# A change to a kernel

A Trainium2 kernel in raw Bass. Each change is traced through the code before it is run; then its result is given, and at the end why.

## The inputs

From the reference program:

~~~python
kernel_name = 'mk_xattn_ffn_d2_seqx_r4_04dcb5'
~~~

The reference program's inputs, by name, type and shape:

~~~text
x: float32 [1, 2048, 256]
ctx_768: float32 [1, 1601, 192]
L0_xattn_Wq: float32 [256, 512]
L0_xattn_Wk: float32 [192, 512]
L0_xattn_Wv: float32 [192, 512]
L0_xattn_Wo: float32 [512, 256]
L0_xattn_bo: float32 [256]
L0_ffn_W_exp: float32 [256, 1024]
L0_ffn_b_exp: float32 [1024]
L0_ffn_up_weights: float32 [10, 512, 2, 2]
L0_ffn_up_bias: float32 [1024]
L0_ffn_down_weights: float32 [10, 512, 2, 2]
L0_ffn_W_con: float32 [1024, 256]
L0_ffn_b_con: float32 [256]
L0_ffn_down_bias: float32 [256]
L1_xattn_Wq: float32 [256, 512]
L1_xattn_Wk: float32 [192, 512]
L1_xattn_Wv: float32 [192, 512]
L1_xattn_Wout: float32 [512, 256]
L1_xattn_bout: float32 [256]
L1_ffn_wqkv: float32 [2, 256, 1536]
L1_ffn_q_scale: float32 [2, 64]
L1_ffn_k_scale: float32 [2, 64]
L1_ffn_wo: float32 [2, 512, 256]
L1_ffn_ln_g: float32 [2, 256]
L1_ffn_ln_b: float32 [2, 256]
L1_ffn_w1: float32 [2, 256, 1364]
L1_ffn_b1: float32 [2, 1364]
L1_ffn_w2: float32 [2, 682, 256]
L1_ffn_b2: float32 [2, 256]
~~~

## The kernel

This version passes the check below. Parts that the changes do not touch are left out, as marked.

~~~python
import numpy as np
import concourse.bass as bass
from concourse import mybir
from contextlib import ExitStack
F32 = mybir.dt.float32
F32R = mybir.dt.float32r
BF16 = mybir.dt.bfloat16
ALU = mybir.AluOpType
ACT = mybir.ActivationFunctionType
AX = mybir.AxisListType
P = 128
NQ = 2048
D = 256
DT = D // P
NC_ = 1601
DC = 192
HEADS, DH = 8, 64
INNER = HEADS * DH
PAIRS = HEADS // 2
CH = 512
NCH = NQ // CH
LATE = NCH - 1
KT = -(-NC_ // P)
# ... lines 24 to 26 left out
HT0 = HID0 // P
# ... lines 28 to 38 left out
class Scope:
    def __init__(self, nc, tag):
        self.nc, self.tag, self.stack, self.sems = nc, tag, ExitStack(), []
# ... lines 42 to 48 left out
    def sb(self, name, shape, dt=F32):
        return self.stack.enter_context(self.nc.sbuf_tensor(f"{self.tag}_{name}", shape, dt))
    def over(self, name, at, shape, dt):
        return self.nc.alloc_sbuf_tensor_at(f"{self.tag}_{name}", shape, dt, offset=at)
    def ps(self, name, shape, dt=F32):
        return self.stack.enter_context(self.nc.psum_tensor(f"{self.tag}_{name}", shape, dt))
    def sem(self, name):
        self.sems.append(self.nc.alloc_semaphore(f"{self.tag}_{name}"))
        return self.sems[-1]
    def block(self):
        return self.stack.enter_context(self.nc.Block())
class Norm:
    def __init__(self, s, src, dst, ones_mean, eps, banks, source_ready=None):
        self.src, self.dst, self.ones_mean, self.eps, self.banks = src, dst, ones_mean, eps, banks
        self.source_ready = source_ready
        self.sq = s.sb("sq", [P, 2, DT, CH])
        self.std = s.sb("std", [P, 2, CH])
        self.rstd = s.sb("rstd", [P, 2, CH])
        self.mean_ps = s.ps("mean", [P, banks, CH])
        self.var_ps = s.ps("var", [P, banks, CH])
        self.mean_done = s.sem("mean_done")
        self.centred = s.sem("centred")
        self.squared = s.sem("squared")
        self.var_done = s.sem("var_done")
        self.std_done = s.sem("std_done")
        self.rstd_done = s.sem("rstd_done")
        self.normed = s.sem("normed")
# ... lines 76 to 82 stand in the diff
            pe.wait_ge(self.centred, c - self.banks + 1)
        for k in range(DT):
            last = pe.matmul(self.mean_ps[:, c % self.banks, :], self.ones_mean[:, :], self.src[:, k, self.chunk(c)],
                             start=k == 0, stop=k == DT - 1)
        last.then_inc(self.mean_done, 1)
    def variance(self, pe, c):
        pe.wait_ge(self.squared, c + 1)
        if c >= self.banks:
            pe.wait_ge(self.std_done, c - self.banks + 1)
        for k in range(DT):
            last = pe.matmul(self.var_ps[:, c % self.banks, :], self.ones_mean[:, :], self.sq[:, c % 2, k, :],
                             start=k == 0, stop=k == DT - 1)
        last.then_inc(self.var_done, 1)
    def centre(self, dve, c):
        dve.wait_ge(self.mean_done, c + 1)
        b = c % self.banks
        dve.tensor_tensor(self.dst[:, :, self.chunk(c)], self.src[:, :, self.chunk(c)],
                          self.mean_ps[:, b:b + 1, :].broadcast_to([P, DT, CH]), ALU.subtract).then_inc(self.centred, 1)
    def square(self, act, c):
        act.wait_ge(self.centred, c + 1)
        if c >= 2:
            act.wait_ge(self.var_done, c - 1)
        act.activation(self.sq[:, c % 2, :, :], self.dst[:, :, self.chunk(c)], ACT.Square).then_inc(self.squared, 1)
    def root(self, act, c):
        act.wait_ge(self.var_done, c + 1)
        if c >= 2:
            act.wait_ge(self.rstd_done, c - 1)
        act.activation(self.std[:, c % 2, :], self.var_ps[:, c % self.banks, :], ACT.Sqrt,
                       bias=self.eps[:, 0:1]).then_inc(self.std_done, 1)
    def invert(self, dve, c):
        dve.wait_ge(self.std_done, c + 1)
        if c >= 2:
            dve.wait_ge(self.normed, c - 1)
        dve.reciprocal(self.rstd[:, c % 2, :], self.std[:, c % 2, :]).then_inc(self.rstd_done, 1)
    def scale(self, pool, c):
        pool.wait_ge(self.rstd_done, c + 1)
        pool.wait_ge(self.squared, c + 1)
        part = self.dst[:, :, self.chunk(c)]
# ... lines 121 to 125 left out
def load_attention_weights(eng, done, w, wv_sb, wq, wk, wv):
    for dst, src in ((w[:, :, 0, :], wk), (wv_sb, wv)):
        eng.dma_start(dst[:, 0, :], src[0:P, :]).then_inc(done, 16)
        for h in range(2):
            eng.dma_start(dst[h * DH:(h + 1) * DH, 1, :], src[P:DC, :]).then_inc(done, 16)
# ... lines 131 to 142 left out
class Fold:
    def __init__(self, s):
        self.exp_u = s.sb("exp_u", [P, HT0, WD])
        self.within_t = s.sb("within_t", [P, HT0, P])
# ... lines 147 to 153 stand in the diff
    up_w, down_w = a["L0_ffn_up_weights"], a["L0_ffn_down_weights"]
    TX = NQ // P
    with Scope(nc, "load") as s:
# ... lines 157 to 170 left out
        c_in, w_in, exp_in, bias_in, hot_in, pairs_in, last_in, kept_in = [
            s.sem(n) for n in ("c_in", "w_in", "exp_in", "bias_in", "hot_in", "pairs_in", "last_in", "kept_in")]
# ... lines 173 to 182 left out
        norm = Norm(s, resid, hn, ones_mean, eps, 1, (taken, lambda c: DT * (c + 1)))
# ... lines 184 to 189 left out
        def _(sp):
            slow = dict(allow_slow_non_contiguous=True)
# ... lines 192 to 202 left out
                sp.dma_start(last_pairs[:, d, :, :], w[SPREAD].rearrange("k i j -> k (i j)").unsqueeze(0).broadcast_to([P, HT0 * P // 2, 4])).then_inc(last_in, 16)
            load_attention_weights(sp, w_in, *weights)
# ... lines 205 to 215 stand in the diff
                pool.wait_ge(norm.normed, d + 2)
# ... lines 217 to 221 left out
                for j in range(2):
                    rows = slice(j * P // 2, (j + 1) * P // 2)
                    pool.tensor_tensor(out[rows], factors[rows, :, :, :, j], before[rows], ALU.mult).then_inc(whole, 1)
                    pool.wait_ge(whole, 2 * d + j + 1)
            pool.memset(ident[:, :], 0.0).then_inc(ident_zero, 1)
            pool.memset(ones_mean[:, :], 1.0 / D).then_inc(consts, 1)
            pool.memset(ones64[:, :], 1.0).then_inc(consts, 1)
            pool.memset(eps[:, :], EPS).then_inc(consts, 1)
# ... lines 230 to 238 left out
        def _(pe):
            def turn(n):
                src, k, rows, tiles = groups[n]
# ... lines 242 to 339 left out
        def _(dve):
# ... lines 341 to 356 left out
            for n, (src, k, rows, tiles) in enumerate(groups):
# ... lines 358 to 360 left out
                dve.tensor_copy(dst[0:rows, k, t0:t0 + toks],
                                tp[0:rows, n % 4, :, :].rearrange("p j q -> p (j q)")[:, 0:toks]).then_inc(taken, 1)
# ... lines 363 to 374 left out
CHUNKS = PAIRS * NCH
STEPS = CHUNKS * KT
# ... lines 377 to 386 left out
DIVIDE_AT = 12
# ... lines 388 to 394 stand in the diff
    maxima = lambda g: [("max", g, qt, j) for j in range(4) for qt in range(4)]
    def group(g):
        p, u = divmod(g - 1, NCH)
        keys = units(p + 1, u) if p + 1 < PAIRS else []
# ... lines 399 to 414 left out
    norm = lambda kind: [(kind, 0, 0, 0)]
# ... lines 416 to 443 left out
    for n in range(STEPS + 2):
# ... lines 445 to 461 left out
        if g and g < CHUNKS:
            if t == SUMS_AFTER:
                out.append(("sums", g - 1, 0, 0))
            if t == DIVIDE_AT:
                out.append(("divide", g - 1, 0, 0))
    queries = [op for op in out if op[0] == "project" and op[2] >= 4 and op[1] * NCH + op[2] - 4 > 1]
    for op in queries:
# ... lines 469 to 473 left out
        if out[at - 1][0] == "invert":
# ... lines 475 to 482 stand in the diff
        k_hi = [s.sb(f"k_hi{b}", [P, KEYW], F32R) for b in range(2)]
# ... lines 484 to 498 left out
        st = s.ps("st", [P, 2, 2, CH])
        av = s.ps("av", [P, CH])
        ring = s.ps("ring", [P, RINGS, CH])
        consts_set = s.sem("consts_set")
        v_made, v_copied = s.sem("v_made"), s.sem("v_copied")
        ring_full, ring_read, sums_copied = s.sem("ring_full"), s.sem("ring_read"), s.sem("sums_copied")
        cast, k_copied, kd_made, kd_halved, kd_done = s.sem("cast"), s.sem("k_copied"), s.sem("kd_made"), s.sem("kd_halved"), s.sem("kd_done")
        topped, turned, shift_in = s.sem("topped"), s.sem("turned"), s.sem("shift_in")
        scored, exped, weighed, summed = s.sem("scored"), s.sem("exped"), s.sem("weighed"), s.sem("summed")
# ... lines 508 to 514 stand in the diff
        late = slice(LATE * CH, NQ)
# ... lines 516 to 519 left out
        units = {op[1:]: n for n, op in enumerate(op for op in order if op[0] == "project")}
# ... lines 521 to 548 left out
        def k_block(u):
# ... lines 550 to 561 stand in the diff
                                     negmax_t[4 * h:4 * h + 4, g % 2, :].bitcast(F32)).then_inc(shift_in, 16)
                if kind == "divide":
# ... lines 564 to 575 stand in the diff
        def _(pool):
            pool.memset(shift[:, :, :].bitcast(F32), 0.0).then_inc(consts_set, 1)
            pool.memset(ones_r[:, :].bitcast(F32), 1.0).then_inc(consts_set, 1)
            for op in order:
                kind, n, u, _ = op
                if kind == "scores":
                    g, t = divmod(n, KT)
                    if t == 0 or n >= STEPS - KT + LAST_ADDED:
                        continue
                    rows = key_rows(t)
                    pool.wait_ge(exped, n + 1)
                    if t == 1:
                        if g == 0:
                            pool.wait_ge(var_done, 1)
                        if g >= 2:
                            pool.wait_ge(ring_full, slots[("sums", g - 2, 0, 0)] + 1)
# ... lines 592 to 595 left out
                    pool.tensor_tensor(psum_p[0:rows, g % 2, :, :], probs[0:rows, n % PBUFS, :, :], a[0:rows],
                                       ALU.add).then_inc(summed, 1)
                if kind == "scale":
                    pool.wait_ge(rstd_done, 4)
                    pool.wait_ge(squared, 1)
                    part = hn[:, :, late]
                    pool.tensor_tensor(part, part, std.broadcast_to([P, DT, CH]), ALU.mult).then_inc(normed, 1)
# ... lines 603 to 608 left out
                if kind == "divide":
# ... lines 610 to 614 left out
                    if g >= 2:
                        pool.wait_ge(o_stored[g % 2], 16 * (g // 2))
                    pool.tensor_tensor(o_sb[:, g % 2, :], av_sb[:, g % 2, :], s_sb[:, g % 2, :], ALU.mult).then_inc(outed, 1)
        @block.scalar
        def _(act):
            for op in order:
                kind, p, u, t = op
                if kind == "project":
                    r = slots[op]
                    act.wait_ge(ring_full, r + 1)
                    if u < 4:
# ... lines 626 to 630 left out
                        act.activation(k_hi[p % 2][:, k_block(u)], ring[:, r % RINGS, 0:m], ACT.Copy).then_inc(cast, 1)
# ... lines 632 to 671 left out
        def _(dve):
            for op in order:
                kind, p, u, t = op
                if kind == "split":
                    r = slots[("project", p, u, 0)]
                    bank = ring[:, r % RINGS, :]
                    dve.wait_ge(cast, units[(p, u, 0)] + 1)
# ... lines 679 to 723 left out
                if kind == "centre":
                    dve.wait_ge(mean_done, 1)
                    dve.tensor_tensor(hn[:, :, late], resid[:, :, late], av[:, :].unsqueeze(1).broadcast_to([P, DT, CH]),
                                      ALU.subtract).then_inc(centred, 1)
                if kind == "recip":
# ... lines 729 to 734 stand in the diff
                    part = s_sb[:, g % 2, i * P:(i + 1) * P]
# ... lines 736 to 742 stand in the diff
                    pe.wait_ge(*slot_reads[r - RINGS])
            for op in order:
                kind, p, u, t = op
                r = slots.get(op)
                if kind in ("mean", "variance"):
                    if kind == "variance":
                        pe.wait_ge(squared, 1)
                    for k in range(DT):
                        rows = resid[:, k, late] if kind == "mean" else psum_p[:, 0, k, :]
                        last = pe.matmul(av[:, :], ones_mean[:, :], rows, start=k == 0, stop=k == DT - 1)
                    last.then_inc(mean_done if kind == "mean" else var_done, 1)
# ... lines 754 to 783 left out
                if kind == "max":
# ... lines 785 to 787 left out
                    if needed > in_place:
                        in_place = needed
                        pe.wait_ge(cast, needed)
# ... lines 791 to 795 left out
                if kind == "turn":
# ... lines 797 to 802 stand in the diff
                    pair = g // NCH
                    b = pair % 2
                    rows, keys = key_rows(kt), slice(kt * P, kt * P + key_rows(kt))
# ... lines 806 to 811 left out
                    if n >= 2:
                        pe.wait_ge(exped, n - 1)
                    terms = [(kd_hi[b], q_hi[g % QBUFS]), (kd_lo[b], q_hi[g % QBUFS]), (kd_hi[b], q_lo[g % QBUFS])]
                    for i, (a, x) in enumerate(terms):
                        for h in range(2):
# ... lines 817 to 822 stand in the diff
                            last = pe.matmul(st[0:rows, n % 2, h, :], ones_r[halves[h], :], shift[halves[h], g % 2, :],
                                             start=False, stop=True, skip_group_check=True)
                    last.then_inc(scored, 1)
                if kind == "values":
                    n = p
                    g, kt = divmod(n, KT)
                    rows, pair = key_rows(kt), g // NCH
                    pe.wait_ge(exped, n + 1)
# ... lines 831 to 839 left out
                if kind == "tilesum":
                    r = slots[("sums", CHUNKS - 1, 0, 0)]
                    rows = key_rows(p % KT)
# ... lines 843 to 845 left out
                    for h in range(2):
                        pe.matmul(ring[halves[h], r % RINGS, :], ones64[0:rows, :], probs[0:rows, p % PBUFS, h, :],
                                  start=begins, stop=False)
                if kind == "sums":
                    final = p == CHUNKS - 1
# ... lines 851 to 853 left out
                    for h in range(2):
                        last = pe.matmul(ring[halves[h], r % RINGS, :], ones64[:, :], psum_p[:, p % 2, h, :],
# ... lines 856 to 929 stand in the diff
                norm.square(act, c)
# ... lines 931 to 966 stand in the diff
        UPS = HT0 * (STAGES - WITHIN)
# ... lines 968 to 979 left out
        def factors(item):
# ... lines 981 to 983 left out
            own, other = (side, side), ((side, 1 - side) if d == 0 else (1 - side, side))
# ... lines 985 to 1003 stand in the diff
                    k, half = divmod(n, 2)
                    if n >= 2:
                        pe.wait_ge(act_freed, n - 1)
                    pe.wait_ge(combined, UPS if half else UPS - 4)
                    for j in range(4):
                        t = 4 * half + j
                        last = pe.transpose(ring[:, n % 2, j * P:(j + 1) * P], exp_t[:, t, k * P:(k + 1) * P], ident[:, :])
                    last.then_inc(ring_full, 1)
            def apply_down(n):
# ... lines 1013 to 1015 left out
                for j in range(2):
# ... lines 1017 to 1037 stand in the diff
                apply_down(n)
        @block.scalar
        def _(act):
            act.dma_start(con[0][:, :, :], a["L0_ffn_W_con"].rearrange("(t p) d -> p t d", p=P)).then_inc(con_in, 16)
            def keep(st, d, tiles=range(HT0)):
                for t in tiles:
                    item = (d, st, t)
                    m = number[item]
                    if m >= 4:
                        act.wait_ge(combined, m - 3)
                    if m == UPS:
                        act.wait_ge(con_in, 16)
                    if done_before(item):
                        act.wait_ge(combined, done_before(item))
                    wd = D if d else WD
                    act.activation(tmp[:, m % 4, 0:wd], source(item)[0][:, t, :], ACT.Copy, scale=factors(item)[0]).then_inc(kept, 1)
# ... lines 1054 to 1080 stand in the diff
        def _(dve):
            def combine(st, d, tiles=range(HT0)):
                for t in tiles:
                    item = (d, st, t)
                    m = number[item]
                    src, dst = source(item)
                    wd = D if d else WD
                    other = t ^ (1 << (st - WITHIN))
                    if m == UPS:
                        dve.wait_ge(con_in, 16)
                    dve.wait_ge(kept, m + 1)
                    if done_before(item):
                        dve.wait_ge(combined, done_before(item))
                    dve.scalar_tensor_tensor(dst[:, t, :], src[:, other, :], factors(item)[1], tmp[:, m % 4, 0:wd],
# ... lines 1095 to 1127 stand in the diff
            norm.scale_all(pool)
def butterfly_ffn_phase(nc, hn, w_up, b_up, w_down, b_out, resid, ones_mean, eps, *next_weights):
    STAGED = 4
    with Scope(nc, "ffn0") as s:
# ... lines 1132 to 1138 left out
        ps = s.ps("ps", [P, 2, CH])
        made = s.sem("made")
        gelued = s.sem("gelued")
        out_done = s.sem("out_done")
        added = s.sem("added")
# ... lines 1144 to 1146 left out
        norm = Norm(s, resid, hn, ones_mean, eps, 1, (added, lambda c: DT * (c + 1)))
# ... lines 1148 to 1154 left out
        def _(pe):
            def up(c):
                pe.wait_ge(x_split, c + 1)
                for j in range(HT0):
# ... lines 1159 to 1169 left out
                    last.then_inc(made, 1)
            def down(c):
                for m in range(DT):
# ... lines 1173 to 1175 left out
                    if n >= 2:
                        pe.wait_ge(added, n - 1)
# ... lines 1178 to 1193 left out
        def _(act):
            for n in range(NCH * HT0):
                c, j = divmod(n, HT0)
                act.wait_ge(made, n + 1)
                if n >= STAGED:
                    act.wait_ge(g_split, n - STAGED + 1)
                act.activation(gel[:, n % STAGED, :], hid[:, n % 4, :], ACT.Gelu, bias=b_up[:, j:j + 1]).then_inc(gelued, 1)
# ... lines 1201 to 1207 left out
        def _(dve):
            count = 0
            def split(dst, at, src, done):
                nonlocal count
                count += 1
                dve.tensor_copy(dst[0][at], src).then_inc(leading, 1)
                dve.wait_ge(leading, count)
                dve.tensor_tensor(dst[1][at], src, dst[0][at].bitcast(F32), ALU.subtract).then_inc(done, 1)
            def split_x(c):
                if c >= 2:
                    dve.wait_ge(made, (c - 1) * HT0)
                split(x, (slice(None), c % 2), hn[:, :, c * CH:(c + 1) * CH], x_split)
            def add(n):
                c, m = divmod(n, DT)
                dve.wait_ge(out_done, n + 1)
                part = resid[:, m, c * CH:(c + 1) * CH]
                dve.scalar_tensor_tensor(part, ps[:, m, :], b_out[:, m:m + 1], part, ALU.add, ALU.add).then_inc(added, 1)
# ... lines 1225 to 1228 left out
            for c in range(NCH + 1):
                if c + 1 < NCH:
                    split_x(c + 1)
                for j in range(HT0):
# ... lines 1233 to 1238 left out
                    if c == 0 and j in (3, 6):
                        half = (slice(None), slice(j // 6 * HT0 // 2, (j // 6 + 1) * HT0 // 2))
                        split(down_w, half, w_down[half], w_split)
# ... lines 1242 to 1251 stand in the diff
UNITS = 2 * PAIRS
# ... lines 1253 to 1274 left out
def layers_phase(nc, tag, a, wqkv, y, y_mid, resid, resid_at, resid_dram, cst, ident, ones_mean, eps):
    with Scope(nc, tag) as s:
        PB = 4
        wo = s.sb("wo", [P, PAIRS, D])
# ... lines 1279 to 1290 left out
        norm = sq[:, 0, :]
# ... lines 1292 to 1305 left out
        hn = s.over("hn", hn_at, [P, DT, CH], F32)
# ... lines 1307 to 1311 left out
        banks = s.ps("banks", [P, 4, CH])
# ... lines 1313 to 1316 left out
        sem = s.sem
# ... lines 1318 to 1322 left out
        exped, o_copied = sem("exped"), sem("o_copied")
# ... lines 1324 to 1354 left out
                sem, count = {"P": (squared, UNITS), "V": (v_copied, WPC), "B": (qk_done, UNITS)}[kind]
# ... lines 1356 to 1500 left out
            def mean(c, l):
                pe.wait_ge(mid_done, DT * (c + 1))
                back_free(pe, c, 0)
                for k in range(DT):
                    last = pe.matmul(back[:, 0, :], ones_mean[:, :], y_mid[:, k, toks(c, l, k)], start=k == 0, stop=k == DT - 1)
                last.then_inc(back_full, 1)
            def variance(c):
                pe.wait_ge(hsquared, c + 1)
                back_free(pe, c, 1)
                for k in range(DT):
                    last = pe.matmul(back[:, 1, :], ones_mean[:, :], gel[:, k, :], start=k == 0, stop=k == DT - 1)
                last.then_inc(back_full, 1)
# ... lines 1513 to 1826 left out
    for st in range(SPREAD):
# ... lines 1828 to 1830 left out
    def __init__(self, s, a, cst, y, y_mid, wqkv):
        self.a, self.cst, self.y, self.y_mid, self.wqkv = a, cst, y, y_mid, wqkv
        self.sel_t = s.sb("sel_t", [P, UNITS, P])
        self.loaded, self.sel_in, self.qkv_in, self.converted = [s.sem(n) for n in ("loaded", "sel_in", "qkv_in", "converted")]
        self.sel_done = s.sem("sel_done")
    def load(self, sp):
        sp.dma_start(self.sel_t[:, :, :], self.a["c_sel_t"]).then_inc(self.sel_in, 16)
        sp.dma_start(self.cst["low"][:, :], self.a["c_low"]).then_inc(self.loaded, 16)
        for i, n in enumerate(("mask", "mask_first")):
            sp.dma_start(self.cst[n][:, :], self.a["c_masks"][:, i, :]).then_inc(self.loaded, 16)
        sp.dma_start(self.cst["sel"][:, :, :], self.a["c_sel"]).then_inc(self.loaded, 16)
        sp.dma_start(self.wqkv[2][:, :, :], self.a["L1_ffn_wqkv"][0].rearrange("(k p) n -> p k n", p=P)).then_inc(self.qkv_in, 16)
        sp.dma_start(self.cst["table"][:, :, :], self.cst["tables"][:, :, 0:CH]).then_inc(self.loaded, 16)
        scales = self.cst["scales"]
        for l in range(LAYERS):
            for i, n in enumerate(("L1_ffn_q_scale", "L1_ffn_k_scale")):
                sv = self.a[n][l].rearrange("(p a) -> p a", a=1)
                for r in (0, DH):
                    sp.dma_start(scales[r:r + DH, l, i, 0:1], sv).then_inc(self.loaded, 16)
                    sp.dma_start(scales[r:r + DH // 2, l, i, 1:2], sv[DH // 2:DH]).then_inc(self.loaded, 16)
                    sp.dma_start(scales[r + DH // 2:r + DH, l, i, 1:2], sv[0:DH // 2]).then_inc(self.loaded, 16)
# ... lines 1852 to 1879 left out
def store_phase(nc, a, b, ident, out):
    TX = NQ // P
    with Scope(nc, "store") as s:
# ... lines 1883 to 1891 left out
        def _(pool):
            for c in range(NCH):
                part = slice(c * CH, (c + 1) * CH)
                pool.tensor_tensor(y[:, :, part], a[:, :, part], b[:, :, part], ALU.add).then_inc(summed, 1)
# ... lines 1896 to 1917 left out
def transformer_kernel(nc, a, out):
    with Scope(nc, "all") as s:
        ident = s.sb("ident", [P, P])
        ones_mean = s.sb("ones_mean", [P, P])
        ones64 = s.sb("ones64", [P, DH])
        eps = s.sb("eps", [P, 1])
        resid_at = -(-nc.sbuf_base // 32) * 32
        resid = s.sb("resid", [P, DT, NQ])
        o_dram = nc.dram_tensor("o_scratch", (INNER, NQ), F32, kind="Internal").ap()
        with Scope(nc, "ctx") as s1:
            ctx_t = s1.sb("ctx_t", [P, 2, NC_ + 1])
            hn = s1.sb("hn", [P, DT, NQ])
            with Scope(nc, "bf") as s2:
                w_up = s2.sb("w_up", [P, DT, HID0])
                w_down = s2.sb("w_down", [P, HT0, D])
                b_up = s2.sb("b_up", [P, HT0])
                b_out = s2.sb("b_out", [P, DT])
# ... lines 1935 to 1949 stand in the diff
        "L0_ffn_W_exp", "L0_ffn_b_exp", "L0_ffn_up_weights", "L0_ffn_up_bias", "L0_ffn_down_weights",
        "L0_ffn_W_con", "L0_ffn_b_con", "L0_ffn_down_bias",
        "L1_xattn_Wq", "L1_xattn_Wk", "L1_xattn_Wv", "L1_xattn_Wout", "L1_xattn_bout",
# ... lines 1953 to 1969 left out
~~~

## The check

Each version is built for the chip and then run in the instruction-level simulator with its race detector on. The run must end, and the outputs must be finite and agree with the reference within bounds. A version can fail by a data race, a semaphore race, a deadlock, NaN or inf, wrong values, a read of memory that it has not written, or a refusal by the build. The simulator fills memory that was never written with NaN and refuses most reads of bytes that still belong to an earlier tile.

## Change 1, to the kernel above

~~~diff
--- before.py
+++ after.py
@@ -76,7 +76,7 @@
     def chunk(self, c):
         return slice(c * CH, (c + 1) * CH)
     def mean(self, pe, c):
-        if self.source_ready:
+        if self.source_ready and self.source_ready[1](c) > 0:
             sem, count = self.source_ready
             pe.wait_ge(sem, count(c))
         if c >= self.banks:
@@ -147,7 +147,6 @@
         self.big = s.sb("big", [P, 2, (STAGES - WITHIN) * 4, 4])
         self.biases = s.sb("biases", [P, DT, 2])
         self.upb = s.sb("upb", [P, HT0])
-        self.o_bias = s.sb("o_bias", [P, DT])
 def load_phase(nc, a, ident, ones_mean, ones64, eps, resid, ctx_t, hn, fold, *weights):
     xv = a["x"].rearrange("b (t p) d -> p (b t) d", p=P)
     ctx = a["ctx_768"]
@@ -205,11 +204,10 @@
             for d, w in ((1, down_w), (0, up_w)):
                 sp.dma_start(fold.big[:, d, :, :], w[WITHIN:].rearrange("s (k p) i j -> (s k) p (i j)", p=P).rearrange("n p e -> p n e"),
                              **slow).then_inc(kept_in, 16)
-            sp.dma_start(fold.o_bias[:, :], a["L0_xattn_bo"].rearrange("(k p) -> p k", p=P), **slow).then_inc(kept_in, 16)
             sp.dma_start(fold.upb[:, :], a["L0_ffn_up_bias"].rearrange("(t p) -> p t", p=P), **slow).then_inc(kept_in, 16)
             for i, n in enumerate(("L0_ffn_b_con", "L0_ffn_down_bias")):
                 sp.dma_start(fold.biases[:, :, i], a[n].rearrange("(t p) -> p t", p=P), **slow).then_inc(kept_in, 16)
-            sp.wait_ge(kept_in, 16 * 6)
+            sp.wait_ge(kept_in, 16 * 5)
         @block.gpsimd
         def _(pool):
             def last_stage(d):
@@ -388,7 +386,10 @@
 LAST_ADDED = 8
 NORM_AT = {2 + 2 * i: [("recip", 0, i, 0)] for i in range(4)}
 NORM_AT[9] = [("scale", 0, 0, 0)]
-LAST_PAIR = CHUNKS - NCH
+TAIL = 2
+class Tail:
+    def __init__(self, w, w_src, bias, bias_src, rows):
+        self.w, self.w_src, self.bias, self.bias_src, self.rows = w, w_src, bias, bias_src, rows
 def attention_order():
     units = lambda p, u: [("project", p, u, 0), ("split", p, u, 0)]
     query = lambda g: units(g // NCH, 4 + g % NCH) if g < CHUNKS else []
@@ -475,8 +476,9 @@
             at -= 1
         out[at:at] = [op, ("split",) + op[1:]]
     g = CHUNKS - 1
-    return out + [("sums", g, 0, 0)] + [("invert", g, i, 0) for i in range(4)] + [("divide", g, 0, 0)]
-def attention_phase(nc, tag, resid, hn, ctx_t, w, wv, o_dram, ident, ones_mean, ones64, eps, ahead=None):
+    out += [("sums", g, 0, 0)] + [("invert", g, i, 0) for i in range(4)] + [("divide", g, 0, 0)]
+    return out + [("out", c, m, 0) for c in range(TAIL) for m in range(DT)]
+def attention_phase(nc, tag, resid, hn, ctx_t, w, wv, o_dram, ident, ones_mean, ones64, eps, out):
     with Scope(nc, tag) as s:
         q_hi = [s.sb(f"q_hi{b}", [P, CH], F32R) for b in range(QBUFS)]
         q_lo = [s.sb(f"q_lo{b}", [P, CH], F32R) for b in range(QBUFS)]
@@ -508,7 +510,8 @@
         av_copied = s.sem("av_copied")
         inverted, outed = s.sem("inverted"), s.sem("outed")
         o_stored = [s.sem(f"o_stored{i}") for i in range(2)]
-        ahead_in = s.sem("ahead_in")
+        w_in, made, added = s.sem("w_in"), s.sem("made"), s.sem("added")
+        rows_in = [s.sem(f"rows_in{c}") for c in range(TAIL)]
         mean_done, centred, squared, var_done = s.sem("mean_done"), s.sem("centred"), s.sem("squared"), s.sem("var_done")
         std_done, rstd_done, normed = s.sem("std_done"), s.sem("rstd_done"), s.sem("normed")
         std = o_sb[:, 1:2, :]
@@ -550,12 +553,13 @@
             return slice(KCOLS[u][0], sum(KCOLS[u]))
         @block.sync
         def _(sp):
-            if ahead:
-                out_w, out_w_src, first_rows = ahead
-                sp.dma_start(out_w, out_w_src.rearrange("(k p) d -> p k d", p=P)).then_inc(ahead_in, 16)
+            sp.dma_start(out.w, out.w_src.rearrange("(k p) d -> p k d", p=P)).then_inc(w_in, 16)
+            sp.dma_start(out.bias, out.bias_src.rearrange("(k p) -> p k", p=P), allow_slow_non_contiguous=True).then_inc(w_in, 16)
             for op in order:
                 kind, g, _, _ = op
                 if kind == "turn":
+                    if g == 0:
+                        sp.wait_ge(consts_set, 2)
                     sp.wait_ge(ring_read, reads_at[op])
                     for h in range(2):
                         sp.dma_start(shift[h * DH:h * DH + 1, g % 2, :].bitcast(F32).rearrange("a (t q) -> a t q", q=P),
@@ -564,12 +568,12 @@
                     p, c = divmod(g, NCH)
                     sp.wait_ge(outed, g + 1)
                     sp.dma_start(o_dram[p * P:(p + 1) * P, c * CH:(c + 1) * CH], o_sb[:, g % 2, :]).then_inc(o_stored[g % 2], 16)
-                    if ahead and g == LAST_PAIR + 1:
-                        sp.wait_ge(o_stored[LAST_PAIR % 2], 16 * (LAST_PAIR // 2 + 1))
+                    if p == PAIRS - 1 and 1 <= c <= TAIL:
+                        if c == TAIL:
+                            sp.wait_ge(cast, units[(PAIRS - 1, 4 + NCH - 1, 0)] + 1)
+                        sp.wait_ge(o_stored[(g - 1) % 2], 16 * ((g - 1) // 2 + 1))
                         for k in range(PAIRS):
-                            sp.dma_start(first_rows[k], o_dram[k * P:(k + 1) * P, 0:CH]).then_inc(ahead_in, 16)
-            if ahead:
-                sp.wait_ge(ahead_in, 16 * (PAIRS + 1))
+                            sp.dma_start(out.rows[c - 1][k], o_dram[k * P:(k + 1) * P, (c - 1) * CH:c * CH]).then_inc(rows_in[c - 1], 16)
             for i in range(2):
                 sp.wait_ge(o_stored[i], 16 * CHUNKS // 2)
         @block.gpsimd
@@ -729,6 +733,11 @@
                     dve.wait_ge(std_done, 1)
                     part = std[:, 0, u * P:(u + 1) * P]
                     dve.reciprocal(part, part).then_inc(rstd_done, 1)
+                if kind == "out":
+                    n = DT * p + u
+                    dve.wait_ge(made, n + 1)
+                    part = resid[:, u, p * CH:(p + 1) * CH]
+                    dve.scalar_tensor_tensor(part, st[:, p, u, :], out.bias[:, u:u + 1], part, ALU.add, ALU.add).then_inc(added, 1)
                 if kind == "invert":
                     g, i = p, u
                     dve.wait_ge(sums_copied, g + 1)
@@ -736,7 +745,6 @@
                     dve.reciprocal(part, part).then_inc(inverted, 1)
         @block.tensor
         def _(pe):
-            pe.wait_ge(consts_set, 2)
             in_place = 0
             def ring_free(r):
                 if r >= RINGS:
@@ -797,6 +805,15 @@
                     ring_free(r)
                     pe.wait_ge(topped, p + 1)
                     pe.transpose(ring[0:8, r % RINGS, 0:P], top[:, p % 2, :], ident[:, :]).then_inc(ring_full, 1)
+                if kind == "out":
+                    if p == 0 and u == 0:
+                        pe.wait_ge(w_in, 32)
+                        pe.wait_ge(exped, STEPS)
+                    if u == 0:
+                        pe.wait_ge(rows_in[p], 16 * PAIRS)
+                    for k in range(PAIRS):
+                        last = pe.matmul(st[:, p, u, :], out.w[:, k, u * P:(u + 1) * P], out.rows[p][k], start=k == 0, stop=k == PAIRS - 1)
+                    last.then_inc(made, 1)
                 if kind == "scores":
                     n = p
                     g, kt = divmod(n, KT)
@@ -817,6 +834,8 @@
                             last = pe.matmul(st[0:rows, n % 2, h, :], a[halves[h], keys], x[halves[h], :],
                                              start=kt < 2 and i == 0, stop=kt >= 2 and i == 2, skip_group_check=True)
                     if kt < 2:
+                        if n == 0:
+                            pe.wait_ge(consts_set, 2)
                         if kt == 0:
                             pe.wait_ge(shift_in, 32 * (g + 1))
                         for h in range(2):
@@ -856,74 +875,73 @@
                                          start=not final, stop=True)
                     last.then_inc(ring_full, 1)
 class Output:
-    def __init__(self, s, o_dram, wo, bo, resid, banks):
-        self.o_dram, self.wo, self.bo, self.resid, self.banks = o_dram, wo, bo, resid, banks
+    def __init__(self, s, o_dram, wo, bo, resid):
+        self.o_dram, self.wo, self.bo, self.resid = o_dram, wo, bo, resid
         self.w = s.sb("o_w", [P, PAIRS, D])
         self.bias = s.sb("o_bias", [P, DT])
-        self.o = s.sb("o", [P, PAIRS, NQ])
-        self.ps = s.ps("o_ps", [P, banks, CH])
+        self.o = s.sb("o", [P, PAIRS, NQ - TAIL * CH])
+        self.ps = s.ps("o_ps", [P, DT * (NCH - TAIL), CH])
         self.w_in = s.sem("o_w_in")
         self.bias_in = s.sem("o_bias_in")
-        self.o_in = [s.sem(f"o_in{c}") for c in range(NCH)]
+        self.o_in = [s.sem(f"o_in{c}") for c in range(TAIL, NCH)]
         self.made = s.sem("o_made")
         self.added = s.sem("o_added")
-    def load_chunk(self, sp, c):
-        if c == 0:
-            sp.dma_start(self.w[:, :, :], self.wo.rearrange("(k p) d -> p k d", p=P)).then_inc(self.w_in, 16)
-        sp.dma_start(self.o[:, :, c * CH:(c + 1) * CH],
-                     self.o_dram[:, c * CH:(c + 1) * CH].rearrange("(k p) q -> p k q", p=P)).then_inc(self.o_in[c], 16)
-        if c == 0:
-            sp.dma_start(self.bias[:, :], self.bo.rearrange("(k p) -> p k", p=P), allow_slow_non_contiguous=True).then_inc(self.bias_in, 16)
-    def product(self, pe, i):
-        n, k = divmod(i, PAIRS)
-        c, m = divmod(n, DT)
-        if i == 0:
+    def load(self, sp):
+        sp.dma_start(self.w[:, :, :], self.wo.rearrange("(k p) d -> p k d", p=P)).then_inc(self.w_in, 16)
+        for c in range(TAIL, NCH):
+            i = c - TAIL
+            sp.dma_start(self.o[:, :, i * CH:(i + 1) * CH],
+                         self.o_dram[:, c * CH:(c + 1) * CH].rearrange("(k p) q -> p k q", p=P)).then_inc(self.o_in[i], 16)
+        sp.dma_start(self.bias[:, :], self.bo.rearrange("(k p) -> p k", p=P), allow_slow_non_contiguous=True).then_inc(self.bias_in, 16)
+    def product(self, pe, c, m):
+        i = c - TAIL
+        if i == 0 and m == 0:
             pe.wait_ge(self.w_in, 16)
-        if k == 0 and m == 0:
-            pe.wait_ge(self.o_in[c], 16)
-        if k == 0 and n >= self.banks:
-            pe.wait_ge(self.added, n - self.banks + 1)
-        last = pe.matmul(self.ps[:, n % self.banks, :], self.w[:, k, m * P:(m + 1) * P], self.o[:, k, c * CH:(c + 1) * CH],
-                         start=k == 0, stop=k == PAIRS - 1)
-        if k == PAIRS - 1:
-            last.then_inc(self.made, 1)
-    def add(self, dve, n):
-        c, m = divmod(n, DT)
+        if m == 0:
+            pe.wait_ge(self.o_in[i], 16)
+        for k in range(PAIRS):
+            last = pe.matmul(self.ps[:, DT * i + m, :], self.w[:, k, m * P:(m + 1) * P], self.o[:, k, i * CH:(i + 1) * CH],
+                             start=k == 0, stop=k == PAIRS - 1)
+        last.then_inc(self.made, 1)
+    def add(self, dve, c, m):
+        n = DT * (c - TAIL) + m
         if n == 0:
             dve.wait_ge(self.bias_in, 16)
         dve.wait_ge(self.made, n + 1)
         part = self.resid[:, m, c * CH:(c + 1) * CH]
-        dve.scalar_tensor_tensor(part, self.ps[:, n % self.banks, :], self.bias[:, m:m + 1], part,
-                                 ALU.add, ALU.add).then_inc(self.added, 1)
+        dve.scalar_tensor_tensor(part, self.ps[:, n, :], self.bias[:, m:m + 1], part, ALU.add, ALU.add).then_inc(self.added, 1)
 def output_phase(nc, tag, o_dram, wo, bo, resid, resid_dram, dst, ones_mean, eps, for_layers):
     with Scope(nc, tag) as s:
         constants = Constants(s, *for_layers)
         spilled = s.sem("spilled")
-        out = Output(s, o_dram, wo, bo, resid, 4)
-        norm = Norm(s, resid, dst, ones_mean, eps, 2, (out.added, lambda c: DT * (c + 1)))
+        out = Output(s, o_dram, wo, bo, resid)
+        norm = Norm(s, resid, dst, ones_mean, eps, 2, (out.added, lambda c: DT * (c + 1 - TAIL)))
         block = s.block()
         @block.sync
         def _(sp):
-            for c in range(NCH):
-                out.load_chunk(sp, c)
+            out.load(sp)
             constants.load(sp)
             for c in range(NCH):
-                sp.wait_ge(out.added, DT * (c + 1))
+                if c >= TAIL:
+                    sp.wait_ge(out.added, DT * (c + 1 - TAIL))
                 part = slice(c * CH, (c + 1) * CH)
                 sp.dma_start(resid_dram.rearrange("k p n -> p k n")[:, :, part], resid[:, :, part]).then_inc(spilled, 16)
             sp.wait_ge(spilled, 16 * NCH)
             sp.wait_ge(constants.loaded, 16 * LOADED)
         @block.tensor
         def _(pe):
-            per_chunk = DT * PAIRS
-            for c in range(NCH + 1):
-                for i in range(per_chunk):
-                    if c < NCH:
-                        out.product(pe, c * per_chunk + i)
-                    if c and i == PAIRS:
-                        norm.mean(pe, c - 1)
-                if c:
-                    norm.variance(pe, c - 1)
+            norm.mean(pe, 0)
+            norm.mean(pe, 1)
+            norm.variance(pe, 0)
+            norm.variance(pe, 1)
+            out.product(pe, 2, 0)
+            out.product(pe, 2, 1)
+            out.product(pe, 3, 0)
+            norm.mean(pe, 2)
+            out.product(pe, 3, 1)
+            norm.variance(pe, 2)
+            norm.mean(pe, 3)
+            norm.variance(pe, 3)
         @block.scalar
         def _(act):
             for c in range(NCH):
@@ -931,36 +949,39 @@
                 norm.root(act, c)
         @block.vector
         def _(dve):
-            for c in range(NCH + 1):
-                for m in range(DT):
-                    if c < NCH:
-                        out.add(dve, DT * c + m)
-                    if m == 0 and c:
-                        norm.centre(dve, c - 1)
-                if c:
-                    norm.invert(dve, c - 1)
+            norm.centre(dve, 0)
+            norm.centre(dve, 1)
+            norm.invert(dve, 0)
+            norm.invert(dve, 1)
+            out.add(dve, 2, 0)
+            out.add(dve, 2, 1)
+            norm.centre(dve, 2)
+            out.add(dve, 3, 0)
+            out.add(dve, 3, 1)
+            norm.centre(dve, 3)
+            norm.invert(dve, 2)
+            norm.invert(dve, 3)
             constants.convert_sel(dve)
         @block.gpsimd
         def _(pool):
             constants.convert_masks(pool)
             constants.split_weights(pool)
             norm.scale_all(pool)
-def mid_phase(nc, a, ident, w_up, b_up, w_down, b_out, o_dram, o_first, o_w, fold, resid, hn, ones_mean, eps):
+def mid_phase(nc, a, ident, w_up, b_up, w_down, b_out, o_dram, o_w, fold, resid, hn, ones_mean, eps):
     big, exp_u = fold.big, fold.exp_u
-    O_BANKS = 4
     with Scope(nc, "mid") as s:
         exp_t = s.sb("exp_t", [P, HT0, WD])
         con = [s.sb(f"con{i}", [P, HT0, D]) for i in range(2)]
         tmp = s.sb("tmp", [P, 4, WD])
-        o = s.sb("o", [P, PAIRS, NQ - CH])
+        o = s.sb("o", [P, PAIRS, NQ - TAIL * CH])
         ring = s.ps("ring", [P, 2, CH])
-        o_ps = s.ps("o_ps", [P, O_BANKS, CH])
+        o_ps = s.ps("o_ps", [P, DT * (NCH - TAIL), CH])
         con_in = s.sem("con_in")
-        o_in = [s.sem(f"o_in{c}") for c in range(1, NCH)]
+        o_in = [s.sem(f"o_in{c}") for c in range(TAIL, NCH)]
         ring_full, act_freed = s.sem("ring_full"), s.sem("act_freed")
         kept, combined = s.sem("kept"), s.sem("combined")
         made, added = s.sem("made"), s.sem("added")
-        norm = Norm(s, resid, hn, ones_mean, eps, 1, (added, lambda c: DT * (c + 1)))
+        norm = Norm(s, resid, hn, ones_mean, eps, 1, (added, lambda c: DT * (c + 1 - TAIL)))
         block = s.block()
         items = across_items()
         number = {item: n for n, item in enumerate(items)}
@@ -985,19 +1006,17 @@
             return [big[:, d, 4 * b + pair, 2 * i + j:2 * i + j + 1] for i, j in (own, other)]
         @block.sync
         def _(sp):
-            for c in range(1, NCH):
-                sp.dma_start(o[:, :, (c - 1) * CH:c * CH], o_dram[:, c * CH:(c + 1) * CH].rearrange("(k p) q -> p k q", p=P)).then_inc(o_in[c - 1], 16)
+            for c in range(NCH - TAIL):
+                sp.dma_start(o[:, :, c * CH:(c + 1) * CH],
+                             o_dram[:, (c + TAIL) * CH:(c + TAIL + 1) * CH].rearrange("(k p) q -> p k q", p=P)).then_inc(o_in[c], 16)
         @block.tensor
         def _(pe):
             def out_product(c, m):
-                n = DT * c + m
-                if c and m == 0:
-                    pe.wait_ge(o_in[c - 1], 16)
-                if n >= O_BANKS:
-                    pe.wait_ge(added, n - O_BANKS + 1)
+                n = DT * (c - TAIL) + m
+                if m == 0:
+                    pe.wait_ge(o_in[c - TAIL], 16)
                 for k in range(PAIRS):
-                    rows = o_first[k] if c == 0 else o[:, k, (c - 1) * CH:c * CH]
-                    last = pe.matmul(o_ps[:, n % O_BANKS, :], o_w[:, k, m * P:(m + 1) * P], rows, start=k == 0, stop=k == PAIRS - 1)
+                    last = pe.matmul(o_ps[:, n, :], o_w[:, k, m * P:(m + 1) * P], o[:, k, (c - TAIL) * CH:(c - TAIL + 1) * CH], start=k == 0, stop=k == PAIRS - 1)
                 last.then_inc(made, 1)
             def turn_up():
                 for n in range(4):
@@ -1017,21 +1036,17 @@
                     t = 2 * n + j
                     last = pe.matmul(ring[:, r % 2, j * D:(j + 1) * D], fold.within_t[:, t, :], con[1][:, t, :], start=True, stop=True)
                 last.then_inc(ring_full, 1)
-            out_product(0, 0)
-            out_product(0, 1)
-            out_product(1, 0)
             norm.mean(pe, 0)
-            out_product(1, 1)
-            out_product(2, 0)
             norm.variance(pe, 0)
             norm.mean(pe, 1)
+            out_product(2, 0)
             out_product(2, 1)
-            turn_up()
             norm.variance(pe, 1)
             norm.mean(pe, 2)
             out_product(3, 0)
             out_product(3, 1)
             norm.variance(pe, 2)
+            turn_up()
             norm.mean(pe, 3)
             norm.variance(pe, 3)
             for n in range(4):
@@ -1054,27 +1069,28 @@
             def take(r, dst):
                 act.wait_ge(ring_full, r + 1)
                 act.activation(dst, ring[:, r % 2, :], ACT.Copy).then_inc(act_freed, 1)
-            keep(7, 0)
+            keep(7, 0, range(4))
+            norm.square(act, 0)
+            keep(7, 0, range(4, HT0))
+            norm.root(act, 0)
             keep(8, 0)
-            keep(9, 0)
-            norm.square(act, 0)
+            norm.square(act, 1)
+            keep(9, 0, range(4))
+            norm.root(act, 1)
+            keep(9, 0, range(4, HT0))
+            norm.square(act, 2)
             keep(9, 1, range(4))
-            norm.root(act, 0)
-            norm.square(act, 1)
+            norm.root(act, 2)
             keep(9, 1, range(4, HT0))
             for n in range(4):
                 k, half = divmod(n, 2)
                 take(UP_OUT + n, w_up[:, k, half * CH:(half + 1) * CH])
-            norm.root(act, 1)
+            norm.square(act, 3)
             keep(8, 1, range(4))
-            norm.square(act, 2)
+            norm.root(act, 3)
             keep(8, 1, range(4, HT0))
-            norm.root(act, 2)
-            keep(7, 1, range(4))
-            norm.square(act, 3)
-            keep(7, 1, range(4, HT0))
-            norm.root(act, 3)
-            act.wait_ge(made, NCH * DT)
+            keep(7, 1)
+            act.wait_ge(made, (NCH - TAIL) * DT)
             for n in range(4):
                 take(DOWN_OUT + n, w_down[:, 2 * n:2 * n + 2, :].rearrange("p t d -> p (t d)"))
         @block.vector
@@ -1095,33 +1111,32 @@
                                              ALU.mult, ALU.add).then_inc(combined, 1)
             def add(c):
                 for m in range(DT):
-                    n = DT * c + m
+                    n = DT * (c - TAIL) + m
                     dve.wait_ge(made, n + 1)
                     part = resid[:, m, c * CH:(c + 1) * CH]
-                    dve.scalar_tensor_tensor(part, o_ps[:, n % O_BANKS, :], fold.o_bias[:, m:m + 1], part, ALU.add, ALU.add).then_inc(added, 1)
+                    dve.scalar_tensor_tensor(part, o_ps[:, n, :], b_out[:, m:m + 1], part, ALU.add, ALU.add).then_inc(added, 1)
+            norm.centre(dve, 0)
             combine(7, 0)
-            combine(8, 0)
-            add(0)
-            combine(9, 0)
-            norm.centre(dve, 0)
-            add(1)
+            norm.invert(dve, 0)
+            combine(8, 0, range(4))
+            norm.centre(dve, 1)
+            combine(8, 0, range(4, HT0))
+            add(2)
+            combine(9, 0, range(4))
+            norm.centre(dve, 2)
+            combine(9, 0, range(4, HT0))
+            add(3)
+            norm.invert(dve, 1)
             combine(9, 1, range(4))
-            norm.centre(dve, 1)
-            norm.invert(dve, 0)
-            add(2)
+            norm.invert(dve, 2)
             combine(9, 1, range(4, HT0))
-            norm.invert(dve, 1)
-            combine(8, 1, range(4))
-            norm.centre(dve, 2)
-            add(3)
-            combine(8, 1, range(4, HT0))
             norm.centre(dve, 3)
-            combine(7, 1, range(4))
-            norm.invert(dve, 2)
-            combine(7, 1, range(4, HT0))
+            combine(8, 1)
             norm.invert(dve, 3)
+            combine(7, 1)
             dve.wait_ge(combined, len(items))
             dve.tensor_tensor(b_up[:, :], exp_t[:, :, D], fold.upb[:, :], ALU.add)
+            dve.wait_ge(added, DT * (NCH - TAIL))
             dve.tensor_tensor(b_out[:, :], fold.biases[:, :, 0], fold.biases[:, :, 1], ALU.add)
         @block.gpsimd
         def _(pool):
@@ -1242,10 +1257,11 @@
                     if c >= 2 and j == 3:
                         norm.centre(dve, c - 2)
                 if c:
-                    for m in range(DT):
-                        add(DT * (c - 1) + m)
+                    add(DT * (c - 1))
                 if c >= 2:
                     norm.invert(dve, c - 2)
+                if c:
+                    add(DT * (c - 1) + 1)
         @block.gpsimd
         def _(pool):
             norm.scale_all(pool, LATE)
@@ -1935,15 +1951,18 @@
                 att_w = w_up[:, :, :].rearrange("p k (i n) -> p k i n", i=2)
                 att_wv = w_down[:, 0:HT0 // 2, :].rearrange("p (k i) d -> p k (i d)", k=2)
                 out_w = w_down[:, HT0 // 2:HT0, :]
-                first_rows = [att_wv[:, 0, :], att_wv[:, 1, :], att_w[:, 0, 0, :], att_w[:, 1, 0, :]]
+                tail_rows = [[att_wv[:, 0, :], att_wv[:, 1, :], att_w[:, 0, 0, :], att_w[:, 1, 0, :]],
+                             [hn[:, k, c * CH:(c + 1) * CH] for k in range(DT) for c in (NCH - 2, NCH - 1)]]
                 att_in = lambda l: [a[f"L{l}_xattn_W{n}"] for n in "qkv"]
                 with Scope(nc, "fold") as s3:
                     fold = Fold(s3)
                     load_phase(nc, a, ident, ones_mean, ones64, eps, resid, ctx_t, hn, fold, att_w, att_wv, *att_in(0))
-                    attention_phase(nc, "att0", resid, hn, ctx_t, att_w, att_wv, o_dram, ident, ones_mean, ones64, eps, (out_w, a["L0_xattn_Wo"], first_rows))
-                    mid_phase(nc, a, ident, w_up, b_up, w_down, b_out, o_dram, first_rows, out_w, fold, resid, hn, ones_mean, eps)
+                    attention_phase(nc, "att0", resid, hn, ctx_t, att_w, att_wv, o_dram, ident, ones_mean, ones64, eps,
+                                    Tail(out_w, a["L0_xattn_Wo"], b_out[:, :], a["L0_xattn_bo"], tail_rows))
+                    mid_phase(nc, a, ident, w_up, b_up, w_down, b_out, o_dram, out_w, fold, resid, hn, ones_mean, eps)
                 butterfly_ffn_phase(nc, hn, w_up, b_up, w_down, b_out, resid, ones_mean, eps, att_w, att_wv, *att_in(1))
-                attention_phase(nc, "att1", resid, hn, ctx_t, att_w, att_wv, o_dram, ident, ones_mean, ones64, eps)
+                attention_phase(nc, "att1", resid, hn, ctx_t, att_w, att_wv, o_dram, ident, ones_mean, ones64, eps,
+                                Tail(out_w, a["L1_xattn_Wout"], b_out[:, :], a["L1_xattn_bout"], tail_rows))
         y = gated_layers(nc, s, a, o_dram, resid, resid_at, ident, ones_mean, eps)
         store_phase(nc, resid, y, ident, out)
 _INS = ["x", "ctx_768", "L0_xattn_Wq", "L0_xattn_Wk", "L0_xattn_Wv", "L0_xattn_Wo", "L0_xattn_bo",
~~~

### Trace

1. Hunks in order.
- `Norm.mean`: the `source_ready` wait is skipped when its count is not positive.
- `Fold`: `o_bias` goes; load phase drops that DMA, and `kept_in` target goes 96 to 80.
- `TAIL = 2`, class `Tail`; `attention_order` appends four `("out", c, m, 0)` ops.
- `attention_phase`: semaphores `w_in`, `made`, `added`, `rows_in[2]`; SP loads `out.w`, `out.bias`, `out.rows`; `consts_set` waits move.
- DVE and PE gain `out`: `st` banks, `resid` chunks 0 and 1.
- `Output` and `output_phase`: chunks 2 and 3 only, new issue orders.
- `mid_phase`: the same, with a new interleave on PE, ACT and DVE; bias from `b_out`.
- FFN: `invert` placed between the two adds.
- Kernel: `tail_rows`, and both attentions get a `Tail`.

2. `kept_in`: the printed increments are two for `big`, one for `upb`, two for `biases`: 5×16 = 80. The new constant matches. Reads of `fold.o_bias` are replaced by `b_out` in the mid-phase `add`.

3. Skipped wait. With `DT * (c + 1 - TAIL)` counts are -2, 0, 2, 4, so chunks 0 and 1 skip. Those chunks of `resid` are written in the attention phase, ahead of this block. Load and FFN counts start at 2, so their waits stay.

4. Moved `consts_set`. Does PE read `ones_r` or `shift` before the wait? The printed use is the shift matmul under `kt < 2`; at `n == 0` the wait stands just before it. SP writes `shift` only after `sp.wait_ge(consts_set, 2)` at turn 0, so the memset of `shift` cannot land on top of the DMA. SP then runs in order for later turns. Pool issues both memsets before any wait, so no cycle forms.

5. Tail loads, chunk 0. At g = 13 (p = 3, c = 1), SP issues its store, then waits `o_stored[0] >= 16*(12//2+1) = 112`. Even groups 0, 2, ..., 12 are seven stores, and store 14 is not yet issued, so 112 means all landed. The rows read come from groups 0, 4, 8, 12, all even. Partial completions cannot fill this count.

6. Chunk 1. At g = 14, the wait is `o_stored[1] >= 16*(13//2+1) = 112`: groups 1, 3, ..., 13, seven stores; the reads need 1, 5, 9, 13. `rows_in[p]` has four DMAs, and PE waits 64. All four must be complete.

7. Are the destinations free? `rows[0]` covers `att_wv` and the k part of `att_w` (`w[:, :, 0, :]` is loaded from `wk`). Keys for pair 3 are `units(p + 1, u)`, issued during pair 2; the output of group 13 follows later PE work through sums, inversion and `outed`. The q half is not overwritten. `rows[1]` is `hn` chunks 2 and 3, four slices of 512 columns. The last query projection, unit (3,7), reads chunk 3; SP waits `cast` at that unit's number plus one. ACT casts only after `ring_full`, so the PE read has ended. The group-14 query was needed for its scores, before divide 14. Ordered.

8. Can that cast wait hang SP? Divide 14 falls at `t == DIVIDE_AT` of group 15, whose scores need that same query. It is met, and turn 15 lies earlier in SP's list. No cycle.

9. `st` reuse: `[P,2,2,CH]` fp32 is four banks, and `st[:, p, u, :]` gives each product a whole bank. `pe.wait_ge(exped, STEPS)` says every exponential has read `st`. Each product begins with `start=k == 0`; the Trainium skill's PSUM page states that the first matmul clears the bits of that bank, so old scores do not add in. DVE reads after `made`, one PSUM tensor, one SBUF tensor and a pointer scalar: legal.

10. `w_in`: two DMAs, wait 32. DVE reads `out.bias` behind `made`, whose PE producer waited for both. `out.w` is `w_down[:, HT0//2:HT0]`, `[P,4,256]`, disjoint from `att_wv`. In the second attention the FFN block that used `w_down` and `b_out` is over. `resid` chunks 0 and 1 do not meet the late norm, which reads chunk 3.

11. Mid PSUM: mean 1, var 1, ring 2, `o_ps` 4 = 8 banks. `o` shrinks to 16 KiB. Each `o_ps` bank is used once, so the removed bank-reuse wait is not needed.

12. Mid order, is there a cycle? PE mean 0 lets DVE `centre(0)`, ACT `square(0)` after keeps 0-3, PE variance 0, mean 1 (`centred >= 1`). DVE combines 0-7, then `invert(0)` after `root(0)`. Keeps 8-15 need `combined` 8 to 12; DVE supplies 12 before `centre(1)`, which needs only mean 1. Out products 2 follow, then `add(2)` gives `added = 2`. Variance 1 needs `squared = 2` and `std_done = 1`; mean 2 needs `added = 2` and `centred = 2`.

13. Continuing: DVE combines 16-19, `centre(2)`, combines 20-23 with keeps 20-23 after `root(1)`. `add(3)` needs made 4, issued after mean 2. Combines 24-27 need keeps issued after `square(2)`. `invert(2)` needs `root(2)`, hence variance 2, issued before `turn_up`. ACT then keeps 28-31 and takes the ring; mean 3 comes after `turn_up`, which needs `combined` 24 and ACT takes, both reachable. Variance 3 frees `root(3)`, and keeps 36-39 need 33 to 36. It finishes.

14. Mid overwrites. `take` writes `w_up`, no longer read as rows. `w_down` is written after `made >= 4`, so `o_w` has been read. `b_out` is rewritten after `added >= 4`. `hn` tail rows were read in the previous phase.

15. Output phase: 2+2+4 banks = 8. Means 0 and 1 need nothing; variance 2 wants `squared = 3`, `std_done = 1`; mean 3 wants `added = 4`, `centred = 2`. DVE does `centre(2)` before `add(3,0)`, and mean 2 was issued before product (3,1): no circle. `invert(2)` waits `normed = 1` from Pool, whose rstd inputs came at `invert(0)`. SP spills chunks 0 and 1 at once; nothing here writes them.

16. FFN: `invert(c - 2)` now comes before the second add of chunk c-1. Would PE need that add first? `mean(c - 1)` waits `added = 2c`, so a hang needs that mean ahead of `variance(c - 2)` on PE. Lines 1178 to 1193 and ACT's tail are left out. Products 2c-2 and 2c-1 wait for `added` 2c-3 and 2c-2, both available before the inversion. The printed lines show no cycle.

17. Weighing: the riskiest new access is the DMA into `hn` chunks 2 and 3, closed by the `cast` wait and `o_stored` at 112. The residual risk is the FFN order in hidden lines. No fault is shown, so a pass is expected.

Verdict before the run: it passes the check (chance of passing: 82 in 100).

### Result

The version passed the check. It also gave the right result on a Trainium2 chip.

## Why change 1 passed

A near version failed with a data race:

~~~text
RaceCondition: Single-core race (core 0)
WRITE(att0_shift) without proper synchronization with prior op WRITE(att0_shift) which is Pool instruction #18, but this WRITE is only synchronized with Pool instructions through #17. The current op is SDMA packets on HWDGE queue of SP (qSPDynamicHW) engines 0,1,2,3 (#34 on engine 0).
Prior Instruction I-564 :  PL Memset out=[dt.float32@att0_shift_set:[[1024, 128], [1, 1024]]] mode=Const constant=0  update:S[att0_consts_set]++1
[cut]
~~~

From that version to this one:

~~~diff
--- before.py
+++ after.py
@@ -511,5 +511,6 @@
         inverted, outed = s.sem("inverted"), s.sem("outed")
         o_stored = [s.sem(f"o_stored{i}") for i in range(2)]
-        w_in, rows_in, made, added = s.sem("w_in"), s.sem("rows_in"), s.sem("made"), s.sem("added")
+        w_in, made, added = s.sem("w_in"), s.sem("made"), s.sem("added")
+        rows_in = [s.sem(f"rows_in{c}") for c in range(TAIL)]
         mean_done, centred, squared, var_done = s.sem("mean_done"), s.sem("centred"), s.sem("squared"), s.sem("var_done")
         std_done, rstd_done, normed = s.sem("std_done"), s.sem("rstd_done"), s.sem("normed")
@@ -558,4 +559,6 @@
                 kind, g, _, _ = op
                 if kind == "turn":
+                    if g == 0:
+                        sp.wait_ge(consts_set, 2)
                     sp.wait_ge(ring_read, reads_at[op])
                     for h in range(2):
@@ -571,5 +574,5 @@
                         sp.wait_ge(o_stored[(g - 1) % 2], 16 * ((g - 1) // 2 + 1))
                         for k in range(PAIRS):
-                            sp.dma_start(out.rows[c - 1][k], o_dram[k * P:(k + 1) * P, (c - 1) * CH:c * CH]).then_inc(rows_in, 16)
+                            sp.dma_start(out.rows[c - 1][k], o_dram[k * P:(k + 1) * P, (c - 1) * CH:c * CH]).then_inc(rows_in[c - 1], 16)
             for i in range(2):
                 sp.wait_ge(o_stored[i], 16 * CHUNKS // 2)
@@ -808,5 +811,5 @@
                         pe.wait_ge(exped, STEPS)
                     if u == 0:
-                        pe.wait_ge(rows_in, 16 * PAIRS * (p + 1))
+                        pe.wait_ge(rows_in[p], 16 * PAIRS)
                     for k in range(PAIRS):
                         last = pe.matmul(st[:, p, u, :], out.w[:, k, u * P:(u + 1) * P], out.rows[p][k], start=k == 0, stop=k == PAIRS - 1)
~~~

The change moves `pe.wait_ge(consts_set, 2)` from the head of the PE stream to just before the first `ones_r`/`shift` matmul at `n == 0`. At the head, it ordered every PE result after Pool's memset of `shift`. SP's first turn DMA into `shift` waits on `ring_read`, downstream of PE work, so it inherited that order without a `consts_set` wait of its own. After the move `ring_read` no longer carries it: the near version's message has that write synchronized with Pool only through #17, one short of the memset.

What removes this race is SP's own line, `if g == 0:` then `sp.wait_ge(consts_set, 2)`, ahead of the turn-0 DMAs. SP issues in order, so later turns inherit it.

The near version lacks that line; its other difference, one `rows_in` semaphore shared by both tail chunks, does not touch `shift`. Its message names the pair: the memset of `att0_shift` (I-564, Pool #18, updating `att0_consts_set`) and a write by SP's HWDGE queue, synchronized with Pool only through #17. Unordered, a late memset could zero freshly loaded shift values; that effect was not run.

The deciding rule comes from the message: two writes to the same bytes by different engines or queues need a synchronized order. The Trainium skill's overview supports it: engines run in parallel and synchronize only through semaphores.

The trace in hindsight. The forecast was right. Step 4 decided it: it asked about the moved wait and closed the PE read with the wait at `n == 0` and the SP write with `sp.wait_ge(consts_set, 2)`, the line the near version lacks. Step 17 ranked the `hn` load as riskier; the near run broke at `shift`. Recounted: 5×16 = 80; `added` counts -2, 0, 2, 4; `o_stored` 112 at groups 13 and 14; 8 banks in both phases. Steps 7 and 8 (order of key projections and turns) and 16 (FFN order on PE) rested partly on left-out lines. The simulator pass settles those doubts for the checker; the chip gave the right result.

To carry over. When a wait at the head of one engine's stream is moved later, list the other queues that were ordered through that engine, and check that a DMA overwriting initialized memory still waits for the initializing write.
